# Graph layer: adjacency products, layer normalisation and hyperbolic linear transform, residual

A Trainium2 kernel in raw Bass, and a series of changes to it. Each change is traced through the code, then its result is given.

The kernel walks an 8192 × 8192 adjacency in 8 × 8 blocks, each split into eight chunks of 128 columns, and multiplies it first by the normalised input `h` (into `hacc`) and then by the tangent features `tan` (into `tacc`, in the last passes also into `hacc`). SP loads blocks into `raw`; ACT writes the rounded part `a_hi`, DVE the remainder `a_lo`, Pool the remainders of the feature operand, and PE adds three products per chunk and feature operand. Task 0 to 7 form row 0, where DVE, Pool and ACT also produce statistics, `rstd`/`shift` and the normalised blocks; later rows run the `mid` stages (residual, normalisation, hyperbolic linear map) between chunks, and the last passes run the `final` stages. Counting semaphores such as `hi_ready`, `lo_ready`, `wlo_ready` and `chunk_used` order chunks and staging across engines, with a ring of `SPLITS` = 4 slots for the split adjacency. Most small stages have their own per-row semaphore, and each has a fixed slot among the row's chunks or, on Pool, among its half-blocks.

## The inputs

The reference program's inputs, by name, type and shape:

~~~text
x: float32 [8192, 128]
adj: float32 [8192, 8192]
L0_gnn_h: float32 [8192, 128]
L1_gnn_weight: float32 [128, 128]
L1_gnn_bias: float32 [128]
~~~

## The kernel

This version passes the check below.

~~~python
from contextlib import ExitStack
import concourse.bass as bass
import numpy as np
from concourse import mybir
from concourse.alu_op_type import AluOpType as ALU
F32 = mybir.dt.float32
F32R = mybir.dt.float32r
ACT = mybir.ActivationFunctionType
AX = mybir.AxisListType
P = 128
N, F = 8192, 128
CH = 8
BLK = CH * P
NB = N // BLK
HALF = CH // 2
BANK = 512
BANKS = BLK // BANK
PAIR = 2
LOADS = CH // PAIR
SPLITS = 4
ALPHA = 0.1
LN_EPS = 1e-5
MIN_NORM = 1e-15
MAX_NORM = 1.0 - 0.004
ARTANH_MAX = float(np.float32(1.0 - 1e-7))
SERIES_BELOW = 0.25
SERIES = [1.0 / k for k in (13, 11, 9, 7, 5, 3)]
MID_ACT = {"normalise": (15, 16), "square": 17, "h2T": 20, "mx": 24, "ln1": 27, "tanh": 31, "square_v": 41, "ln2": 46}
MID_DVE = {"x1": 5, "stats": (7, 9), "xn": 19, "mx2": 26, "av": 37, "v": 39, "vn": 42, "tan": 53}
MID_PE = {"y": 1, "h2T": 14, "mx": 18}
MID_POOL = {"pre": 0, "rstd": 3, "xn": 5, "artanh1": 6, "mxn": 7, "ab": 8, "vn": 11, "c": 12}
FINAL_ACT = {"s": 7, "tanh1": 17, "ln": 21, "tanh2": 26}
FINAL_DVE = {"sn": 9, "r": 12, "rn": 15, "scale": 28, "out": 31}
FINAL_PE = {"s": 5}
FINAL_POOL = {"sn": 3, "series": 4, "nx": 5, "coef": 6}
SAVE = 2
SAVE_BEFORE, SAVE_SMALL = (0, 3), (3, 4)
def block_of(i, t):
    return (i + 3 * t + 2) % NB
def build(nc, x, adj, h0, wt, bias, out):
    with ExitStack() as ctx:
        def sb(name, shape, dt=F32):
            return ctx.enter_context(nc.sbuf_tensor(name, shape, dt))
        def sem(name):
            return ctx.enter_context(nc.semaphore(name))
        def psum(name, shape):
            return ctx.enter_context(nc.psum_tensor(name, shape, F32))
        x1_dram = nc.dram_tensor("x1_scratch", (NB, P, CH * F), F32, kind="Internal").ap()
        h = sb("h", [P, NB * CH * F])
        tan = sb("tan", [P, NB * CH * F])
        part = sb("part", [P, NB * BLK])
        raw = sb("raw", [P, CH, BLK])
        a_hi = sb("a_hi", [P, SPLITS, BLK], F32R)
        a_lo = sb("a_lo", [P, SPLITS, BLK], F32R)
        hw_hi = sb("hw_hi", [P, 2, HALF * F], F32R)
        hw_lo = sb("hw_lo", [P, 2, HALF * F], F32R)
        tw_hi = sb("tw_hi", [P, 2, HALF * F], F32R)
        tw_lo = sb("tw_lo", [P, 2, HALF * F], F32R)
        accT = sb("accT", [P, BLK])
        xin = sb("xin", [P, CH, F])
        h0in = sb("h0in", [P, CH, F])
        z = sb("z", [P, CH, F])
        v = sb("v", [P, CH, F])
        sq = sb("sq", [P, CH, F])
        ident = sb("ident", [P, P])
        zeros = sb("zeros", [P, P], mybir.dt.bfloat16)
        zmove = sb("zmove", [P, BANK], mybir.dt.bfloat16)
        w_sb = sb("w_sb", [P, F])
        hb = sb("hb", [P, 1, F])
        y2 = sb("y2", [P, 1])
        w_hb = sb("w_hb", [P, 1])
        bstat = sb("bstat", [P, CH, 6])
        mv = sb("mv", [P, CH, 2])
        def small(name):
            return sb(name, [P, CH])
        c_mhalf, c_minus, c_eps = (small(n) for n in ("c_mhalf", "c_minus", "c_eps"))
        rstd, shift, s_x, s_m, s_d, s_v = small("rstd"), small("shift"), small("s_x"), small("s_m"), small("s_d"), small("s_v")
        s_n, s_r = small("s_n"), small("s_r")
        lnp, lnm, tnh = small("lnp"), small("lnm"), small("tnh")
        arg, co_a, co_b, co_c = (small(n) for n in ("arg", "co_a", "co_b", "co_c"))
        xinv, mnorm, minv, vinv, sinv, rnorm, at_ = (small(n) for n in
                                                     ("xinv", "mnorm", "minv", "vinv", "sinv", "rnorm", "at"))
        T = [small(f"tmp{n}") for n in range(4)]
        hacc = psum("hacc", [P, BLK])
        tacc = psum("tacc", [P, BLK])
        pt = psum("pt", [P, CH, F])
        dots = psum("dots", [P, CH])
        const_in = sem("const_in")
        x_in = sem("x_in")
        adj_in = [sem(f"adj_in{q}") for q in range(LOADS)]
        rows_in = sem("rows_in")
        x1_in = sem("x1_in")
        stored = sem("stored")
        hi_ready = sem("hi_ready")
        lo_ready = sem("lo_ready")
        chunk_used = sem("chunk_used")
        whi_ready = sem("whi_ready")
        wlo_ready = sem("wlo_ready")
        h_ready = sem("h_ready")
        hacc_saved = sem("hacc_saved")
        acc_saved = sem("acc_saved")
        y_psum = sem("y_psum")
        pre_ready = sem("pre_ready")
        x1_ready = sem("x1_ready")
        h2_ready = sem("h2_ready")
        h2_squared = sem("h2_squared")
        xn_ready = sem("xn_ready")
        h2t_psum = sem("h2t_psum")
        h2t_ready = sem("h2t_ready")
        mx_psum = sem("mx_psum")
        mx_ready = sem("mx_ready")
        ln1_arg = sem("ln1_arg")
        ln1_ready = sem("ln1_ready")
        mx_sums = sem("mx_sums")
        tanh_arg = sem("tanh_arg")
        tanh_ready = sem("tanh_ready")
        a_ready, av_ready, bhb_ready = sem("a_ready"), sem("av_ready"), sem("bhb_ready")
        v_ready = sem("v_ready")
        v_squared = sem("v_squared")
        v_sum = sem("v_sum")
        ln2_arg = sem("ln2_arg")
        ln2_ready = sem("ln2_ready")
        c_ready = sem("c_ready")
        tan_ready = sem("tan_ready")
        stats_ready = sem("stats_ready")
        rstd_ready = sem("rstd_ready")
        s_psum = sem("s_psum")
        s_ready = sem("s_ready")
        r_squared, scaled = sem("r_squared"), sem("scaled")
        sn_ready, rn_ready = sem("sn_ready"), sem("rn_ready")
        f_arg1, f_tanh1 = sem("f_arg1"), sem("f_tanh1")
        f_arg2, f_ln = sem("f_arg2"), sem("f_ln")
        f_arg3, f_tanh2 = sem("f_arg3"), sem("f_tanh2")
        f_coef = sem("f_coef")
        out_ready = sem("out_ready")
        carried = sem("carried")
        pool_const = sem("pool_const")
        zero_ready = sem("zero_ready")
        b_sum, b_arg, b_tanh, b_coef, b_ready = (sem(f"bias_{n}") for n in ("sum", "arg", "tanh", "coef", "ready"))
        def wait_apart(eng, s, value):
            eng.wait_ge(s, value)
            if not isinstance(value, int):
                eng.sem_inc(carried)
        step_sems = {}
        def steps(eng, name):
            if name not in step_sems:
                step_sems[name] = sem("steps_" + name)
            s, n = step_sems[name], [0]
            eng.sem_clear(s)
            def step(ins):
                n[0] += 1
                ins.then_inc(s, 1)
                eng.wait_ge(s, n[0])
            return step
        def blk(i):
            return bass.ds(i * BLK, BLK)
        def half_blk(j, half):
            return bass.ds(j * BLK + half * (HALF * F), HALF * F)
        def flat(t3):
            return t3[:, :, :].rearrange("p c f -> p (c f)")
        def per_row(s):
            return s[:, :].rearrange("p (c o) -> p c o", o=1).to_broadcast([P, CH, F])
        rows_after_first = (1, NB)
        P2 = NB * NB
        PAIRS0 = P2 + NB
        PAIRS = (NB - 1) // 2
        LAST0 = PAIRS0 + PAIRS * NB
        LAST = NB // 2
        def small_row_block(p, t):
            return nc.s_assert_within(NB - 1 - p + t, 1, NB - 1,
                                      skip_runtime_bounds_check_because="that row has blocks t <= p only")
        def row_before(i, bank):
            return bass.ds((i - 1) * BLK + bank * BANK, BANK)
        def finals_of_pair(p, slot, final):
            if slot <= CH * NB // 2:
                final(2 * p + 1, slot, False)
            else:
                final(2 * p + 2, slot - CH * NB // 2, True)
        block = ctx.enter_context(nc.Block())
        @block.sync
        def _(sp):
            def load_block(i, j, task, waits=True):
                for q in range(LOADS):
                    if waits:
                        wait_apart(sp, lo_ready, (task - 1) * CH + (q + 1) * PAIR)
                    sp.dma_start(raw[:, q * PAIR:(q + 1) * PAIR, :].rearrange("p c n -> p (c n)"),
                                 adj[i, j, q]).then_inc(adj_in[q], 16)
            def load_rows(n):
                sp.dma_start(flat(xin), x[n - 1]).then_inc(rows_in, 16)
                sp.dma_start(flat(h0in), h0[n - 1]).then_inc(rows_in, 16)
            def store_x1(n):
                sp.wait_ge(x1_ready, n)
                sp.dma_start(x1_dram[n - 1], flat(xin)).then_inc(stored, 16)
            def x1_buffer(small):
                return z if small else xin
            def load_x1(row, small):
                sp.dma_start(flat(x1_buffer(small)), x1_dram[row]).then_inc(x1_in, 16)
            def store_out(n, row, small):
                wait_apart(sp, out_ready, n)
                sp.dma_start(out[row], flat(x1_buffer(small))).then_inc(stored, 16)
            def load_x(t):
                b = sp.snap((3 * t + 2) % NB) if not isinstance(t, int) else block_of(0, t)
                sp.dma_start(h[:, blk(b)], x[b]).then_inc(x_in, 16)
            load_x(0)
            load_block(0, block_of(0, 0), 0, waits=False)
            sp.wait_ge(x_in, 16)
            load_x(1)
            sp.dma_start(hb[:, 0, :], bias.to_broadcast([P, F])).then_inc(const_in, 16)
            sp.dma_start(w_sb[:, :], wt).then_inc(const_in, 16)
            with sp.Fori(1, NB - 1) as t:
                wait_apart(sp, x_in, 16 * t + 16)
                load_x(t + 1)
                load_block(0, sp.snap((3 * t + 2) % NB), t)
            load_block(0, block_of(0, NB - 1), NB - 1)
            with sp.Fori(*rows_after_first) as i:
                load_rows(i)
                for t in range(NB):
                    load_block(i, block_of(i, t), i * NB + t)
                    if t == 2:
                        store_x1(i)
                    if t == NB - 2:
                        sp.wait_ge(stored, 16 * i)
            load_rows(NB)
            for t in range(NB):
                load_block(0, t, P2 + t)
                if t == 2:
                    store_x1(NB)
            sp.wait_ge(stored, 16 * NB)
            def pair_rows(p, t):
                if t == 0:
                    wait_apart(sp, stored, 16 * (NB - 1) + 32 * p)
                    load_x1(p, False)
                if t == 1:
                    with sp.If(p >= 1):
                        row = nc.s_assert_within(NB - p, 1, NB - 1, skip_runtime_bounds_check_because="p >= 1")
                        store_out(2 * p, row, True)
                if t == 5:
                    wait_apart(sp, stored, 16 * NB + 32 * p)
                    store_out(2 * p + 1, p, False)
                    load_x1(NB - 1 - p, True)
            with sp.Fori(0, PAIRS) as p:
                for t in range(NB):
                    if t == 0:
                        load_block(NB - 1 - p, NB - 1 - p, PAIRS0 + p * NB + t)
                    elif t < PAIRS:
                        with sp.If(p >= t):
                            load_block(NB - 1 - p, small_row_block(p, t), PAIRS0 + p * NB + t)
                        with sp.Else():
                            load_block(p + 1, t, PAIRS0 + p * NB + t)
                    else:
                        load_block(p + 1, t, PAIRS0 + p * NB + t)
                    pair_rows(p, t)
            for t in range(NB - LAST):
                load_block(LAST, LAST + t, LAST0 + t)
                if t == 0:
                    sp.wait_ge(stored, 16 * (NB - 1) + 32 * PAIRS)
                    load_x1(LAST - 1, False)
                if t == 1:
                    store_out(2 * PAIRS, NB - PAIRS, True)
                if t == 2:
                    sp.wait_ge(stored, 16 * NB + 32 * PAIRS)
                    load_x1(LAST, True)
            store_out(NB - 1, LAST - 1, False)
            store_out(NB, LAST, True)
            sp.wait_ge(stored, 32 * NB)
        @block.scalar
        def _(act):
            def stage(j, half, use_h, use_t):
                last = None
                if use_h:
                    last = act.activation(hw_hi[:, half, :], h[:, half_blk(j, half)], ACT.Copy)
                if use_t:
                    last = act.activation(tw_hi[:, half, :], tan[:, half_blk(j, half)], ACT.Copy)
                last.then_inc(whi_ready, 1)
            def chunk(task, c, first=False):
                if c % PAIR == 0:
                    act.wait_ge(adj_in[c // PAIR], (task + 1) * 16)
                if not first or c >= SPLITS:
                    act.wait_ge(chunk_used, task * CH + c - SPLITS + 1)
                act.activation(a_hi[:, c % SPLITS, :], raw[:, c, :], ACT.Copy).then_inc(hi_ready, 1)
            def save_acc(i):
                act.wait_ge(chunk_used, i * NB * CH)
                act.activation(accT[:, 0:BANK], hacc[:, 0:BANK], ACT.Copy,
                               scale=1.0 - ALPHA).then_inc(hacc_saved, 1)
                act.activation(part[:, row_before(i, 0)], tacc[:, 0:BANK], ACT.Copy).then_inc(acc_saved, 1)
            def normalise(dst, src, n, signal, chunks=range(CH)):
                act.wait_ge(rstd_ready, n)
                last = None
                for c in chunks:
                    last = act.activation(dst[:, c, :], src[:, c, :], ACT.Relu, bias=shift[:, c:c + 1],
                                          scale=rstd[:, c:c + 1])
                if c == CH - 1:
                    last.then_inc(signal, 1)
            def norm_h(t, chunks=range(CH)):
                j = act.snap((3 * t + 2) % NB) if not isinstance(t, int) else block_of(0, t)
                hj = h[:, blk(j)].rearrange("p (c f) -> p c f", c=CH)
                normalise(hj, hj, t + 1, h_ready, chunks)
            def ln_pair(n, arg_sem, done_sem):
                act.wait_ge(arg_sem, n)
                act.activation(lnp[:, :], arg[:, :], ACT.Ln, bias=1.0, scale=1.0)
                act.activation(lnm[:, :], arg[:, :], ACT.Ln, bias=1.0, scale=-1.0).then_inc(done_sem, 1)
            def tanh(n, arg_sem, done_sem):
                act.wait_ge(arg_sem, n)
                act.activation(tnh[:, :], arg[:, :], ACT.Tanh).then_inc(done_sem, 1)
            def mid(n, slot):
                for q, place in enumerate(MID_ACT["normalise"]):
                    if slot == place:
                        normalise(z, xin, NB + n, h2_ready, range(q * HALF, (q + 1) * HALF))
                if slot == MID_ACT["square"]:
                    act.wait_ge(h2_ready, n)
                    act.activation(flat(sq), flat(z), ACT.Square).then_inc(h2_squared, 1)
                if slot == MID_ACT["h2T"]:
                    act.wait_ge(h2t_psum, n)
                    act.activation(accT[:, :], flat(pt), ACT.Copy).then_inc(h2t_ready, 1)
                if slot == MID_ACT["mx"]:
                    act.wait_ge(mx_psum, n)
                    act.activation(flat(sq), flat(pt), ACT.Square).then_inc(mx_ready, 1)
                if slot == MID_ACT["ln1"]:
                    ln_pair(n, ln1_arg, ln1_ready)
                if slot == MID_ACT["tanh"]:
                    tanh(n, tanh_arg, tanh_ready)
                if slot == MID_ACT["square_v"]:
                    act.wait_ge(v_ready, n)
                    act.activation(flat(sq), flat(v), ACT.Square).then_inc(v_squared, 1)
                if slot == MID_ACT["ln2"]:
                    ln_pair(n, ln2_arg, ln2_ready)
            def final(n, slot, small):
                if slot == FINAL_ACT["s"]:
                    act.wait_ge(s_psum, n)
                    act.activation(flat(sq), flat(pt), ACT.Square).then_inc(s_ready, 1)
                if slot == FINAL_ACT["tanh1"]:
                    tanh(n, f_arg1, f_tanh1)
                if slot == FINAL_ACT["ln"]:
                    ln_pair(n, f_arg2, f_ln)
                if slot == FINAL_ACT["tanh2"]:
                    tanh(n, f_arg3, f_tanh2)
            def first_row(t, norm, first=False):
                act.wait_ge(h_ready, t + 1)
                for c in range(CH):
                    if c % HALF == 0:
                        stage(block_of(0, t), c // HALF, True, False)
                    chunk(t, c, first)
                    if norm and c in (4, 5):
                        norm_h(t + 1, range((c - 4) * HALF, (c - 3) * HALF))
            norm_h(0)
            first_row(0, True, True)
            with act.Fori(1, NB - 1) as t:
                first_row(t, True)
            act.wait_ge(b_arg, 1)
            act.activation(tnh[:, 0:1], arg[:, 0:1], ACT.Tanh).then_inc(b_tanh, 1)
            first_row(NB - 1, False)
            with act.Fori(*rows_after_first) as i:
                for t in range(NB):
                    j, task = act.snap(block_of(i, t)), i * NB + t
                    def chunks(use_t):
                        for c in range(CH):
                            if use_t and c == 0:
                                act.wait_ge(tan_ready, i if t == NB - 1 else j + 1)
                            if c % HALF == 0:
                                stage(j, c // HALF, True, use_t)
                            if t == 0 and c == SAVE:
                                save_acc(i)
                            chunk(task, c)
                            mid(i, t * CH + c + 1)
                    if t == NB - 1:
                        chunks(True)
                    else:
                        with act.If(j < i):
                            chunks(True)
                        with act.Else():
                            chunks(False)
            for t in range(NB):
                act.wait_ge(tan_ready, NB if t == NB - 1 else NB - 1)
                for c in range(CH):
                    if c % HALF == 0:
                        stage(t, c // HALF, False, True)
                    if t == 0 and c == SAVE:
                        save_acc(NB)
                    chunk(P2 + t, c)
                    mid(NB, t * CH + c + 1)
            with act.Fori(0, PAIRS) as p:
                for t in range(NB):
                    def chunks(j):
                        for c in range(CH):
                            if c % HALF == 0:
                                stage(j, c // HALF, False, True)
                            chunk(PAIRS0 + p * NB + t, c)
                            finals_of_pair(p, t * CH + c + 1, final)
                    if t == 0:
                        chunks(NB - 1 - p)
                    elif t < PAIRS:
                        with act.If(p >= t):
                            chunks(small_row_block(p, t))
                        with act.Else():
                            chunks(t)
                    else:
                        chunks(t)
            for t in range(NB - LAST):
                for c in range(CH):
                    if c % HALF == 0:
                        stage(LAST + t, c // HALF, False, True)
                    chunk(LAST0 + t, c)
                    final(NB - 1, t * CH + c + 1, False)
            for slot in range(CH * LAST + 1):
                final(NB, slot, True)
        @block.vector
        def _(dve):
            def chunk(task, c):
                dve.wait_ge(hi_ready, task * CH + c + 1)
                dve.tensor_tensor(a_lo[:, c % SPLITS, :], raw[:, c, :],
                                  a_hi[:, c % SPLITS, :].bitcast(F32), ALU.subtract).then_inc(lo_ready, 1)
            def save_acc(i):
                dve.wait_ge(chunk_used, i * NB * CH)
                dve.tensor_scalar(accT[:, BANK:BLK], hacc[:, BANK:BLK], 1.0 - ALPHA, None,
                                  ALU.mult).then_inc(hacc_saved, 1)
                dve.tensor_copy(part[:, row_before(i, 1)], tacc[:, BANK:BLK]).then_inc(acc_saved, 1)
            def save_sum(blocks, row, acc):
                wait_apart(dve, chunk_used, blocks * CH)
                dve.tensor_tensor(accT[:, :], acc[:, :], part[:, blk(row)], ALU.add).then_inc(acc_saved, 1)
            def stats(src, chunks=range(CH)):
                step = steps(dve, "stats")
                last = None
                for c in chunks:
                    last = dve.bn_stats(bstat[:, c, :], src[:, c, :])
                step(last)
                for c in chunks:
                    last = dve.bn_aggr(mv[:, c, :], bstat[:, c, :])
                if c == CH - 1:
                    last.then_inc(stats_ready, 1)
            def row_sums(dst, src):
                return dve.tensor_reduce(dst[:, :], src[:, :, :], AX.X, ALU.add)
            def stats_h(t, chunks=range(CH)):
                wait_apart(dve, x_in, 16 * (t + 1))
                j = dve.snap((3 * t + 2) % NB) if not isinstance(t, int) else block_of(0, t)
                stats(h[:, blk(j)].rearrange("p (c f) -> p c f", c=CH), chunks)
            def mid(n, slot):
                if slot == MID_DVE["x1"]:
                    dve.wait_ge(pre_ready, n)
                    dve.wait_ge(y_psum, n)
                    dve.tensor_tensor(xin[:, :, :], pt[:, :, :], xin[:, :, :], ALU.add).then_inc(x1_ready, 1)
                for q, place in enumerate(MID_DVE["stats"]):
                    if slot == place:
                        wait_apart(dve, x1_ready, n)
                        stats(xin, range(q * HALF, (q + 1) * HALF))
                if slot == MID_DVE["xn"]:
                    dve.wait_ge(h2_squared, n)
                    row_sums(s_x, sq).then_inc(xn_ready, 1)
                if slot == MID_DVE["mx2"]:
                    dve.wait_ge(mx_ready, n)
                    dve.tensor_copy(s_d[:, :], dots[:, :])
                    row_sums(s_m, sq).then_inc(mx_sums, 1)
                if slot == MID_DVE["av"]:
                    dve.wait_ge(a_ready, n)
                    dve.tensor_tensor(v[:, :, :], pt[:, :, :], per_row(co_a), ALU.mult).then_inc(av_ready, 1)
                if slot == MID_DVE["v"]:
                    dve.wait_ge(av_ready, n)
                    dve.wait_ge(bhb_ready, n)
                    dve.tensor_tensor(v[:, :, :], v[:, :, :], sq[:, :, :], ALU.add).then_inc(v_ready, 1)
                if slot == MID_DVE["vn"]:
                    dve.wait_ge(v_squared, n)
                    row_sums(s_v, sq).then_inc(v_sum, 1)
                if slot == MID_DVE["tan"]:
                    dve.wait_ge(c_ready, n)
                    tj = tan[:, blk(n - 1)].rearrange("p (c f) -> p c f", c=CH)
                    dve.tensor_tensor(tj, v[:, :, :], per_row(co_c), ALU.mult).then_inc(tan_ready, 1)
            def final(n, slot, small):
                x1 = z if small else xin
                if slot == FINAL_DVE["sn"]:
                    dve.wait_ge(s_ready, n)
                    row_sums(s_n, sq).then_inc(sn_ready, 1)
                if slot == FINAL_DVE["r"]:
                    dve.scalar_tensor_tensor(h0in[:, :, :], pt[:, :, :], 0.0, sq[:, :, :],
                                             ALU.is_gt, ALU.mult).then_inc(r_squared, 1)
                if slot == FINAL_DVE["rn"]:
                    dve.wait_ge(r_squared, n)
                    row_sums(s_r, h0in).then_inc(rn_ready, 1)
                if slot == FINAL_DVE["scale"]:
                    dve.wait_ge(f_coef, n)
                    dve.scalar_tensor_tensor(v[:, :, :], pt[:, :, :], 0.0, per_row(co_c),
                                             ALU.max, ALU.mult).then_inc(scaled, 1)
                if slot == FINAL_DVE["out"]:
                    dve.wait_ge(scaled, n)
                    dve.wait_ge(x1_in, 16 * n)
                    dve.tensor_tensor(x1[:, :, :], x1[:, :, :], v[:, :, :], ALU.add).then_inc(out_ready, 1)
            def first_row(t, norm):
                for c in range(CH):
                    chunk(t, c)
                    if norm and c < 2:
                        stats_h(t + 1, range(c * HALF, (c + 1) * HALF))
            stats_h(0)
            first_row(0, True)
            step = steps(dve, "bias")
            dve.wait_ge(const_in, 32)
            step(dve.tensor_tensor(sq[:, 0, :], hb[:, 0, :], hb[:, 0, :], ALU.mult))
            dve.tensor_reduce(s_n[:, 0:1], sq[:, 0, :], AX.X, ALU.add).then_inc(b_sum, 1)
            with dve.Fori(1, NB - 1) as t:
                first_row(t, True)
            step = steps(dve, "hb")
            dve.wait_ge(b_coef, 1)
            step(dve.tensor_scalar(hb[:, 0, :], hb[:, 0, :], co_c[:, 0:1], None, ALU.mult))
            step(dve.tensor_tensor(sq[:, 0, :], hb[:, 0, :], hb[:, 0, :], ALU.mult))
            dve.tensor_reduce(y2[:, 0:1], sq[:, 0, :], AX.X, ALU.add)
            step(dve.tensor_tensor(sq[:, 1, :], hb[:, 0, :], w_sb[:, :], ALU.mult))
            dve.tensor_reduce(w_hb[:, 0:1], sq[:, 1, :], AX.X, ALU.add).then_inc(b_ready, 1)
            first_row(NB - 1, False)
            with dve.Fori(*rows_after_first) as i:
                for t in range(NB):
                    for c in range(CH):
                        if t == 0 and c == SAVE:
                            save_acc(i)
                        chunk(i * NB + t, c)
                        mid(i, t * CH + c + 1)
            for t in range(NB):
                for c in range(CH):
                    if t == 0 and c == SAVE:
                        save_acc(NB)
                    chunk(P2 + t, c)
                    mid(NB, t * CH + c + 1)
            with dve.Fori(0, PAIRS) as p:
                for t in range(NB):
                    for c in range(CH):
                        if (t, c) == SAVE_BEFORE:
                            save_sum(PAIRS0 + p * NB, p, tacc)
                        if (t, c) == SAVE_SMALL:
                            save_sum(PAIRS0 + p * (NB + 1) + 1, NB - 1 - p, hacc)
                        chunk(PAIRS0 + p * NB + t, c)
                        finals_of_pair(p, t * CH + c + 1, final)
            for t in range(NB - LAST):
                for c in range(CH):
                    if (t, c) == SAVE_BEFORE:
                        save_sum(LAST0, LAST - 1, tacc)
                    chunk(LAST0 + t, c)
                    final(NB - 1, t * CH + c + 1, False)
            save_sum(LAST0 + NB - LAST, LAST, hacc)
            for slot in range(CH * LAST + 1):
                final(NB, slot, True)
        @block.gpsimd
        def _(pool):
            def stage(j, task, half, use_h, use_t):
                wait_apart(pool, whi_ready, task * 2 + half + 1)
                last = None
                if use_h:
                    last = pool.tensor_tensor(hw_lo[:, half, :], h[:, half_blk(j, half)],
                                              hw_hi[:, half, :].bitcast(F32), ALU.subtract)
                if use_t:
                    last = pool.tensor_tensor(tw_lo[:, half, :], tan[:, half_blk(j, half)],
                                              tw_hi[:, half, :].bitcast(F32), ALU.subtract)
                last.then_inc(wlo_ready, 1)
            def arithmetic(name, w=CH):
                step = steps(pool, name)
                def end(ins, done):
                    if done is None:
                        step(ins)
                    else:
                        ins.then_inc(done, 1)
                def tt(o, a, b, op, done=None):
                    end(pool.tensor_tensor(o[:, 0:w], a[:, 0:w], b[:, 0:w], op), done)
                def ts(o, a, s1, op1, s2=None, op2=None, done=None):
                    if op2 is None:
                        end(pool.tensor_scalar(o[:, 0:w], a[:, 0:w], s1, None, op1), done)
                    else:
                        end(pool.tensor_scalar(o[:, 0:w], a[:, 0:w], s1, s2, op1, op2), done)
                def mul(o, a, b, done=None):
                    tt(o, a, b, ALU.mult, done)
                def power(o, a, exponent, done=None):
                    tt(o, a, exponent, ALU.pow, done)
                def norms(inverse, norm, squares, norm_done=None):
                    ts(inverse, squares, MIN_NORM * MIN_NORM, ALU.max)
                    mnorm_sq = T[3]
                    ts(mnorm_sq, squares, MIN_NORM * MIN_NORM, ALU.max)
                    power(inverse, inverse, c_mhalf)
                    mul(norm, mnorm_sq, inverse, norm_done)
                return tt, ts, mul, power, norms
            series_sum, mask = T[0], T[1]
            def series(ops):
                tt, ts, mul, power, norms = ops
                ts(mask, arg, SERIES_BELOW, ALU.is_lt)
                square = T[2]
                mul(square, arg, arg)
                ts(series_sum, square, SERIES[0], ALU.mult, SERIES[1], ALU.add)
                for k in SERIES[2:]:
                    mul(series_sum, series_sum, square)
                    ts(series_sum, series_sum, k, ALU.add)
                mul(series_sum, series_sum, square)
                ts(series_sum, series_sum, 1.0, ALU.add)
                mul(series_sum, series_sum, arg)
            def artanh(ops, o):
                tt, ts, mul, power, norms = ops
                tt(o, lnp, lnm, ALU.subtract)
                ts(o, o, 0.5, ALU.mult)
                tt(series_sum, series_sum, o, ALU.subtract)
                mul(series_sum, series_sum, mask)
                tt(o, o, series_sum, ALU.add)
            def inverse_std(n):
                tt, ts, mul, power, norms = arithmetic("inverse_std")
                wait_apart(pool, stats_ready, n)
                step = steps(pool, "eps")
                step(pool.tensor_tensor(rstd[:, :], mv[:, :, 1], c_eps[:, :], ALU.add))
                power(rstd, rstd, c_mhalf)
                step(pool.tensor_tensor(shift[:, :], mv[:, :, 0], rstd[:, :], ALU.mult))
                ts(shift, shift, -1.0, ALU.mult, done=rstd_ready)
            def mid(n, at):
                if at == MID_POOL["pre"]:
                    step = steps(pool, "pre")
                    wait_apart(pool, rows_in, 32 * n)
                    step(pool.tensor_scalar(h0in[:, :, :], h0in[:, :, :], ALPHA, 0.0, ALU.mult, ALU.add))
                    pool.tensor_tensor(xin[:, :, :], h0in[:, :, :], xin[:, :, :], ALU.add).then_inc(pre_ready, 1)
                if at == MID_POOL["rstd"]:
                    inverse_std(NB + n)
                if at == MID_POOL["xn"]:
                    tt, ts, mul, power, norms = arithmetic("xn")
                    wait_apart(pool, xn_ready, n)
                    norms(xinv, mnorm, s_x)
                    ts(arg, mnorm, ARTANH_MAX, ALU.min, done=ln1_arg)
                if at == MID_POOL["artanh1"]:
                    ops = arithmetic("artanh1")
                    wait_apart(pool, ln1_ready, n)
                    series(ops)
                    artanh(ops, at_)
                    ops[2](xinv, at_, xinv)
                if at == MID_POOL["mxn"]:
                    tt, ts, mul, power, norms = arithmetic("mxn")
                    wait_apart(pool, mx_sums, n)
                    norms(minv, mnorm, s_m)
                    mul(arg, xinv, mnorm, done=tanh_arg)
                if at == MID_POOL["ab"]:
                    tt, ts, mul, power, norms = arithmetic("ab")
                    norm, r, xy, den = tnh, minv, T[0], T[1]
                    wait_apart(pool, tanh_ready, n)
                    ts(norm, tnh, MAX_NORM, ALU.min)
                    mul(r, norm, minv)
                    mul(norm, norm, norm)
                    step = steps(pool, "den")
                    step(pool.tensor_scalar(den[:, :], norm[:, :], y2[:, 0:1], None, ALU.mult))
                    mul(xy, r, s_d)
                    ts(xy, xy, 2.0, ALU.mult, 1.0, ALU.add)
                    tt(den, den, xy, ALU.add)
                    ts(den, den, MIN_NORM, ALU.max)
                    power(den, den, c_minus)
                    step(pool.tensor_scalar(xy[:, :], xy[:, :], y2[:, 0:1], None, ALU.add))
                    mul(xy, xy, r)
                    mul(co_a, xy, den, done=a_ready)
                    ts(norm, norm, -1.0, ALU.mult, 1.0, ALU.add)
                    mul(co_b, norm, den)
                    pool.tensor_tensor(sq[:, :, :], hb[:, :, :].to_broadcast([P, CH, F]), per_row(co_b),
                                       ALU.mult).then_inc(bhb_ready, 1)
                if at == MID_POOL["vn"]:
                    tt, ts, mul, power, norms = arithmetic("vn")
                    wait_apart(pool, v_sum, n)
                    norms(vinv, mnorm, s_v)
                    ts(arg, mnorm, MAX_NORM, ALU.min, done=ln2_arg)
                if at == MID_POOL["c"]:
                    ops = arithmetic("c")
                    wait_apart(pool, ln2_arg, n)
                    series(ops)
                    wait_apart(pool, ln2_ready, n)
                    artanh(ops, at_)
                    ops[2](co_c, at_, vinv, done=c_ready)
            def final(n, at, small):
                if at == FINAL_POOL["sn"]:
                    tt, ts, mul, power, norms = arithmetic("sn")
                    wait_apart(pool, sn_ready, n)
                    norms(sinv, arg, s_n, norm_done=f_arg1)
                    wait_apart(pool, rn_ready, n)
                    norms(xinv, rnorm, s_r)
                if at == FINAL_POOL["series"]:
                    ops = arithmetic("series")
                    wait_apart(pool, f_tanh1, n)
                    wait_apart(pool, f_arg1, n)
                    ops[1](arg, tnh, MAX_NORM, ALU.min, done=f_arg2)
                    wait_apart(pool, f_arg2, n)
                    series(ops)
                if at == FINAL_POOL["nx"]:
                    ops = arithmetic("nx")
                    tt, ts, mul, power, norms = ops
                    wait_apart(pool, f_ln, n)
                    artanh(ops, at_)
                    mul(co_a, at_, sinv)
                    mul(rnorm, rnorm, co_a)
                    ts(rnorm, rnorm, MIN_NORM, ALU.max)
                    ts(arg, rnorm, 1.0, ALU.mult, done=f_arg3)
                    power(rnorm, rnorm, c_minus)
                    mul(co_a, co_a, rnorm)
                if at == FINAL_POOL["coef"]:
                    tt, ts, mul, power, norms = arithmetic("coef")
                    wait_apart(pool, f_tanh2, n)
                    ts(tnh, tnh, MAX_NORM, ALU.min)
                    mul(co_c, tnh, co_a, done=f_coef)
            step = steps(pool, "const")
            step(pool.memset(c_mhalf[:, :], -0.5))
            step(pool.memset(c_eps[:, :], LN_EPS))
            step(pool.memset(c_minus[:, :], -1.0))
            pool.memset(zeros[:, :], 0.0).then_inc(zero_ready, 1)
            pool.memset(zmove[:, :], 0.0).then_inc(zero_ready, 1)
            inverse_std(1)
            step(pool.memset(ident[:, :], 0.0))
            pool.affine_select(out=ident[:, :], in_=ident[:, :], compare_op=ALU.not_equal, fill=1.0,
                               base=0, pattern=[[-1, P]], channel_multiplier=1).then_inc(pool_const, 1)
            def first_row(t, norm):
                for half in range(2):
                    stage((3 * t + 2) % NB, t, half, True, False)
                    if norm and half == 0:
                        inverse_std(t + 2)
            first_row(0, True)
            with pool.Fori(1, NB - 1) as t:
                first_row(t, True)
            tt, ts, mul, power, norms = arithmetic("bias", 1)
            pool.wait_ge(b_sum, 1)
            norms(xinv, arg, s_n, norm_done=b_arg)
            pool.wait_ge(b_tanh, 1)
            ts(co_a, tnh, MAX_NORM, ALU.min)
            mul(co_c, co_a, xinv, done=b_coef)
            first_row(NB - 1, False)
            pool.wait_ge(b_ready, 1)
            with pool.Fori(*rows_after_first) as i:
                for t in range(NB):
                    j, task = pool.snap(block_of(i, t)), i * NB + t
                    def halves(use_t):
                        for half in range(2):
                            stage(j, task, half, True, use_t)
                            mid(i, 2 * t + half)
                    if t == NB - 1:
                        halves(True)
                    else:
                        with pool.If(j < i):
                            halves(True)
                        with pool.Else():
                            halves(False)
            for t in range(NB):
                for half in range(2):
                    stage(t, P2 + t, half, False, True)
                    mid(NB, 2 * t + half)
            with pool.Fori(0, PAIRS) as p:
                for t in range(NB):
                    def halves(j):
                        for half in range(2):
                            stage(j, PAIRS0 + p * NB + t, half, False, True)
                            at = 2 * t + half
                            if at < NB:
                                final(2 * p + 1, at, False)
                            else:
                                final(2 * p + 2, at - NB, True)
                    if t == 0:
                        halves(NB - 1 - p)
                    elif t < PAIRS:
                        with pool.If(p >= t):
                            halves(small_row_block(p, t))
                        with pool.Else():
                            halves(t)
                    else:
                        halves(t)
            for t in range(NB - LAST):
                for half in range(2):
                    stage(LAST + t, LAST0 + t, half, False, True)
                    final(NB - 1, 2 * t + half, False)
            for at in range(NB):
                final(NB, at, True)
        @block.tensor
        def _(pe):
            def product(acc, w_hi, w_lo, half, c, start):
                slot, w = c % SPLITS, bass.ts(c % HALF, F)
                last = None
                for n, (ws, a) in enumerate(((w_hi, a_hi), (w_lo, a_hi), (w_hi, a_lo))):
                    for b in range(BANKS):
                        last = pe.matmul(acc[:, bass.ts(b, BANK)], ws[:, half, w], a[:, slot, bass.ts(b, BANK)],
                                         start=start and n == 0, stop=False, skip_group_check=True)
                return last
            def chunk(task, c, use_h, use_t, start_h=False, acc=tacc, start=False, row=None):
                if c % HALF == 0:
                    pe.wait_ge(wlo_ready, task * 2 + c // HALF + 1)
                pe.wait_ge(lo_ready, task * CH + c + 1)
                last = None
                if use_h:
                    last = product(hacc, hw_hi, hw_lo, c // HALF, c, start_h and c == 0)
                if row is not None:
                    pe.wait_ge(acc_saved, 2 * row)
                    zero_tacc()
                if use_t:
                    last = product(acc, tw_hi, tw_lo, c // HALF, c, start and c == 0)
                last.then_inc(chunk_used, 1)
            def zero_tacc():
                for b in range(BANKS):
                    pe.matmul(tacc[:, bass.ts(b, BANK)], zeros[:, :], zmove[:, :], start=True, stop=False,
                              skip_group_check=True)
            def transpose(src, signal):
                last = None
                for c in range(CH):
                    last = pe.transpose(pt[:, c, :], src(c), ident[:, :])
                last.then_inc(signal, 1)
            def mid(n, slot):
                if slot == MID_PE["y"]:
                    transpose(lambda c: accT[:, bass.ts(c, P)], y_psum)
                if slot == MID_PE["h2T"]:
                    pe.wait_ge(h2_ready, n)
                    transpose(lambda c: z[:, c, :], h2t_psum)
                if slot == MID_PE["mx"]:
                    pe.wait_ge(h2t_ready, n)
                    last = None
                    for c in range(CH):
                        pe.matmul(pt[:, c, :], accT[:, bass.ts(c, P)], w_sb[:, :], start=True, stop=True)
                        last = pe.matmul(dots[:, c:c + 1], accT[:, bass.ts(c, P)], w_hb[:, :], start=True, stop=True)
                    last.then_inc(mx_psum, 1)
            def final(n, slot, small):
                if slot == FINAL_PE["s"]:
                    transpose(lambda c: accT[:, bass.ts(c, P)], s_psum)
            pe.wait_ge(zero_ready, 2)
            pe.wait_ge(pool_const, 1)
            zero_tacc()
            for c in range(CH):
                chunk(0, c, True, False, start_h=True)
            pe.wait_ge(const_in, 32)
            with pe.Fori(1, NB) as t:
                for c in range(CH):
                    chunk(t, c, True, False)
            with pe.Fori(*rows_after_first) as i:
                pe.wait_ge(hacc_saved, 2 * i)
                for t in range(NB):
                    j, task = pe.snap(block_of(i, t)), i * NB + t
                    def chunks(use_t):
                        for c in range(CH):
                            chunk(task, c, True, use_t, start_h=t == 0, row=i if (t, c) == (0, 0) else None)
                            mid(i, t * CH + c + 1)
                    if t == NB - 1:
                        chunks(True)
                    else:
                        with pe.If(j < i):
                            chunks(True)
                        with pe.Else():
                            chunks(False)
            pe.wait_ge(acc_saved, 2 * NB)
            zero_tacc()
            for t in range(NB):
                for c in range(CH):
                    chunk(P2 + t, c, False, True)
                    mid(NB, t * CH + c + 1)
            with pe.Fori(0, PAIRS) as p:
                for t in range(NB):
                    def chunks(acc):
                        if t == 0:
                            wait_apart(pe, acc_saved, 2 * NB + 2 * p)
                        for c in range(CH):
                            chunk(PAIRS0 + p * NB + t, c, False, True, acc=acc, start=t == 0)
                            finals_of_pair(p, t * CH + c + 1, final)
                        if t == 0:
                            wait_apart(pe, acc_saved, 2 * NB + 2 * p + 1)
                            zero_tacc()
                    if t == 0:
                        chunks(hacc)
                    elif t < PAIRS:
                        with pe.If(p >= t):
                            chunks(hacc)
                        with pe.Else():
                            chunks(tacc)
                    else:
                        chunks(tacc)
            pe.wait_ge(acc_saved, 2 * NB + 2 * PAIRS)
            for t in range(NB - LAST):
                for c in range(CH):
                    chunk(LAST0 + t, c, False, True, acc=hacc, start=t == 0)
                    final(NB - 1, t * CH + c + 1, False)
            pe.wait_ge(acc_saved, 2 * NB + 2 * PAIRS + 2)
            final(NB, FINAL_PE["s"], True)
def kernel(x, adj, L0_gnn_h, L1_gnn_weight, L1_gnn_bias):
    import concourse.bacc as bacc
    from concourse.bass_utils import run_bass_kernel_spmd
    def rows(a):
        return np.ascontiguousarray(a).reshape(NB, P, CH * F)
    blocks = np.asarray(adj).reshape(NB, P, CH, NB, P, LOADS, PAIR).transpose(0, 3, 5, 4, 6, 2, 1)
    arrays = {
        "x": rows(x),
        "adj": np.ascontiguousarray(blocks).reshape(NB, NB, LOADS, P, PAIR * BLK),
        "h0": rows(L0_gnn_h),
        "wt": np.ascontiguousarray(np.asarray(L1_gnn_weight).T),
        "bias": np.ascontiguousarray(L1_gnn_bias).reshape(1, F),
    }
    nc = bacc.Bacc("TRN2", target_bir_lowering=False, num_devices=1)
    args = [nc.dram_tensor(n, a.shape, F32, kind="ExternalInput").ap() for n, a in arrays.items()]
    out = nc.dram_tensor("out", (NB, P, CH * F), F32, kind="ExternalOutput").ap()
    build(nc, *args, out)
    r = run_bass_kernel_spmd(nc, [arrays], core_ids=[0])
    return r.results[0]["out"].reshape(N, F)
~~~

## The check

Each version is built for the chip and then run in the instruction-level simulator with its race detector on. The run must end, and the outputs must be finite and agree with the reference within bounds. A version can fail by a data race (a PSUM bank conflict among them), a semaphore race, a deadlock, NaN or inf, wrong values, a read of memory that it has not written, or a refusal by the build. The simulator fills memory that was never written with NaN and refuses most reads of bytes that still belong to an earlier tile.

## Change 1, to the kernel above

~~~diff
--- before.py
+++ after.py
@@ -15,7 +15,7 @@
 HALF = CH // 2
 BANK = 512
 BANKS = BLK // BANK
-PAIR = 2
+PAIR = 1
 LOADS = CH // PAIR
 SPLITS = 4
 ALPHA = 0.1
@@ -33,6 +33,7 @@
 FINAL_DVE = {"sn": 9, "r": 12, "rn": 15, "scale": 28, "out": 31}
 FINAL_PE = {"s": 5}
 FINAL_POOL = {"sn": 3, "series": 4, "nx": 5, "coef": 6}
+NORM_H, STATS_H = (1, 5), (1, 5)
 SAVE = 2
 SAVE_BEFORE, SAVE_SMALL = (0, 3), (3, 4)
 def block_of(i, t):
@@ -179,8 +180,8 @@
         block = ctx.enter_context(nc.Block())
         @block.sync
         def _(sp):
-            def load_block(i, j, task, waits=True):
-                for q in range(LOADS):
+            def load_block(i, j, task, waits=True, loads=range(LOADS)):
+                for q in loads:
                     if waits:
                         wait_apart(sp, lo_ready, (task - 1) * CH + (q + 1) * PAIR)
                     sp.dma_start(raw[:, q * PAIR:(q + 1) * PAIR, :].rearrange("p c n -> p (c n)"),
@@ -202,15 +203,19 @@
                 b = sp.snap((3 * t + 2) % NB) if not isinstance(t, int) else block_of(0, t)
                 sp.dma_start(h[:, blk(b)], x[b]).then_inc(x_in, 16)
             load_x(0)
-            load_block(0, block_of(0, 0), 0, waits=False)
+            load_block(0, block_of(0, 0), 0, waits=False, loads=range(1))
             sp.wait_ge(x_in, 16)
             load_x(1)
+            load_block(0, block_of(0, 0), 0, waits=False, loads=range(1, LOADS))
+            sp.wait_ge(x_in, 32)
+            load_x(2)
             sp.dma_start(hb[:, 0, :], bias.to_broadcast([P, F])).then_inc(const_in, 16)
             sp.dma_start(w_sb[:, :], wt).then_inc(const_in, 16)
-            with sp.Fori(1, NB - 1) as t:
-                wait_apart(sp, x_in, 16 * t + 16)
-                load_x(t + 1)
+            with sp.Fori(1, NB - 2) as t:
+                wait_apart(sp, x_in, 16 * t + 32)
+                load_x(t + 2)
                 load_block(0, sp.snap((3 * t + 2) % NB), t)
+            load_block(0, block_of(0, NB - 2), NB - 2)
             load_block(0, block_of(0, NB - 1), NB - 1)
             with sp.Fori(*rows_after_first) as i:
                 load_rows(i)
@@ -340,8 +345,9 @@
                     if c % HALF == 0:
                         stage(block_of(0, t), c // HALF, True, False)
                     chunk(t, c, first)
-                    if norm and c in (4, 5):
-                        norm_h(t + 1, range((c - 4) * HALF, (c - 3) * HALF))
+                    if norm and c in NORM_H:
+                        q = NORM_H.index(c)
+                        norm_h(t + 1, range(q * HALF, (q + 1) * HALF))
             norm_h(0)
             first_row(0, True, True)
             with act.Fori(1, NB - 1) as t:
@@ -431,6 +437,8 @@
                 return dve.tensor_reduce(dst[:, :], src[:, :, :], AX.X, ALU.add)
             def stats_h(t, chunks=range(CH)):
                 wait_apart(dve, x_in, 16 * (t + 1))
+                if not isinstance(t, int) or t > 0:
+                    wait_apart(dve, rstd_ready, t)
                 j = dve.snap((3 * t + 2) % NB) if not isinstance(t, int) else block_of(0, t)
                 stats(h[:, blk(j)].rearrange("p (c f) -> p c f", c=CH), chunks)
             def mid(n, slot):
@@ -485,16 +493,19 @@
             def first_row(t, norm):
                 for c in range(CH):
                     chunk(t, c)
-                    if norm and c < 2:
-                        stats_h(t + 1, range(c * HALF, (c + 1) * HALF))
+                    if norm and c in STATS_H:
+                        q = STATS_H.index(c)
+                        stats_h(t + 2, range(q * HALF, (q + 1) * HALF))
             stats_h(0)
+            stats_h(1)
             first_row(0, True)
             step = steps(dve, "bias")
             dve.wait_ge(const_in, 32)
             step(dve.tensor_tensor(sq[:, 0, :], hb[:, 0, :], hb[:, 0, :], ALU.mult))
             dve.tensor_reduce(s_n[:, 0:1], sq[:, 0, :], AX.X, ALU.add).then_inc(b_sum, 1)
-            with dve.Fori(1, NB - 1) as t:
+            with dve.Fori(1, NB - 2) as t:
                 first_row(t, True)
+            first_row(NB - 2, False)
             step = steps(dve, "hb")
             dve.wait_ge(b_coef, 1)
             step(dve.tensor_scalar(hb[:, 0, :], hb[:, 0, :], co_c[:, 0:1], None, ALU.mult))
@@ -699,11 +710,17 @@
             def first_row(t, norm):
                 for half in range(2):
                     stage((3 * t + 2) % NB, t, half, True, False)
-                    if norm and half == 0:
-                        inverse_std(t + 2)
-            first_row(0, True)
-            with pool.Fori(1, NB - 1) as t:
+                    if norm and half == 1:
+                        wait_apart(pool, h_ready, t + 2)
+                        inverse_std(t + 3)
+            stage(block_of(0, 0), 0, 0, True, False)
+            inverse_std(2)
+            stage(block_of(0, 0), 0, 1, True, False)
+            wait_apart(pool, h_ready, 2)
+            inverse_std(3)
+            with pool.Fori(1, NB - 2) as t:
                 first_row(t, True)
+            first_row(NB - 2, False)
             tt, ts, mul, power, norms = arithmetic("bias", 1)
             pool.wait_ge(b_sum, 1)
             norms(xinv, arg, s_n, norm_done=b_arg)
@@ -772,9 +789,6 @@
                 last = None
                 if use_h:
                     last = product(hacc, hw_hi, hw_lo, c // HALF, c, start_h and c == 0)
-                if row is not None:
-                    pe.wait_ge(acc_saved, 2 * row)
-                    zero_tacc()
                 if use_t:
                     last = product(acc, tw_hi, tw_lo, c // HALF, c, start and c == 0)
                 last.then_inc(chunk_used, 1)
@@ -813,12 +827,13 @@
                 for c in range(CH):
                     chunk(t, c, True, False)
             with pe.Fori(*rows_after_first) as i:
-                pe.wait_ge(hacc_saved, 2 * i)
+                pe.wait_ge(acc_saved, 2 * i)
+                zero_tacc()
                 for t in range(NB):
                     j, task = pe.snap(block_of(i, t)), i * NB + t
                     def chunks(use_t):
                         for c in range(CH):
-                            chunk(task, c, True, use_t, start_h=t == 0, row=i if (t, c) == (0, 0) else None)
+                            chunk(task, c, True, use_t, start_h=t == 0)
                             mid(i, t * CH + c + 1)
                     if t == NB - 1:
                         chunks(True)
~~~

The change loads `adj` one chunk per DMA, takes first-row statistics two blocks ahead, respaces normalisation, and clears `tacc` at row start after `acc_saved`. Two things are to be checked: whether each `stats_h` overwrites `mv` only after `inverse_std` has read the previous block's values, and whether `inverse_std` overwrites `rstd` and `shift` only after `norm_h` has used them, with no circular wait.

`rstd_ready` rises on the last instruction of `inverse_std(n)`, behind two `step` waits that complete the reads of `mv[:, :, 1]` and `mv[:, :, 0]`. Block t − 1 is statistic number t, read by `inverse_std(t)`. Both halves of `stats_h(t)` pass `wait_apart(dve, rstd_ready, t)` before writing `bstat` or `mv`, so the previous block has been read.

`inverse_std(t + 3)` follows `wait_apart(pool, h_ready, t + 2)`, a count raised by chunk 7 of `norm_h(t + 1)` at c = 5; the half at c = 1 is earlier in ScalarE's strict FIFO (the Trainium skill, "PSUM — Partial Sum Buffer"). `inverse_std(2)` follows `whi_ready` 1, which ACT raises after `h_ready` 1. So `rstd` and `shift` are free each time.

No circle forms: Pool's end of task t needs ACT's and DVE's c = 5 of task t; ACT's c = 1 of task t and DVE's `stats_h(t + 2)` themselves ask of Pool only `inverse_std(t + 2)`, from Pool's task t − 1, or for t = 0 from between Pool's two stages of task 0. Row 0's counts end at eight. `tacc` is cleared after `acc_saved` 2·i, one increment per copied bank.

Verdict: it passes the check.

Result: the version passed the check.

## Change 2, to the kernel above

~~~diff
--- before.py
+++ after.py
@@ -493,8 +493,7 @@
             dve.wait_ge(const_in, 32)
             step(dve.tensor_tensor(sq[:, 0, :], hb[:, 0, :], hb[:, 0, :], ALU.mult))
             dve.tensor_reduce(s_n[:, 0:1], sq[:, 0, :], AX.X, ALU.add).then_inc(b_sum, 1)
-            with dve.Fori(1, NB - 1) as t:
-                first_row(t, True)
+            first_row(0, True)
             step = steps(dve, "hb")
             dve.wait_ge(b_coef, 1)
             step(dve.tensor_scalar(hb[:, 0, :], hb[:, 0, :], co_c[:, 0:1], None, ALU.mult))
@@ -502,6 +501,8 @@
             dve.tensor_reduce(y2[:, 0:1], sq[:, 0, :], AX.X, ALU.add)
             step(dve.tensor_tensor(sq[:, 1, :], hb[:, 0, :], w_sb[:, :], ALU.mult))
             dve.tensor_reduce(w_hb[:, 0:1], sq[:, 1, :], AX.X, ALU.add).then_inc(b_ready, 1)
+            with dve.Fori(1, NB - 1) as t:
+                first_row(t, True)
             first_row(NB - 1, False)
             with dve.Fori(*rows_after_first) as i:
                 for t in range(NB):
~~~

The change moves DVE's first-row loop after the "hb" bias computation and puts a `first_row(0, True)` call where the loop stood. Two things are to be checked: whether Pool can reach its `b_coef` increment without chunks that DVE produces only after its `b_coef` wait, and whether DVE splits each first-row task exactly once so that `lo_ready` and `stats_ready` match their waiters' counts.

Pool raises `b_coef` after its loop `pool.Fori(1, NB - 1)`, which runs tasks 1 to 6. Iteration 2 calls `inverse_std(4)` and waits for `stats_ready` 4. DVE arrives at `dve.wait_ge(b_coef, 1)` having raised `stats_ready` three times: block 0 once and block 1 in each of two `first_row(0, True)` calls. The next statistics sit in DVE's loop behind that wait, so DVE waits for Pool and Pool for DVE: a deadlock, if the run got there.

It breaks earlier, because the repeated call precedes the `b_coef` wait in DVE's stream. The first call's `chunk(0, 0)` and `chunk(0, 1)` raise `lo_ready` to 2, and SP's task 1 load with q = 0 waits for exactly (1 − 1)·8 + 2 = 2. It then rewrites `raw[:, 0:2, :]` and takes `adj_in[0]` to 32.

The second `chunk(0, 0)` waits for `hi_ready` 1, already met, and neither that count nor the first call's `hi_ready` 8 asks more of `adj_in[0]` than 16. Its subtraction reads `raw[:, 0, :]` with nothing ordering it against the task 1 transfer: a data race on `raw`.

Verdict: it fails with a data race.

Result: the version failed with a data race.

~~~text
RaceCondition: Single-core race (core 0)
READ(raw) without proper synchronization with prior op WRITE(raw) that updates adj_in0 to 32, but this READ only waited on adj_in0 >= 16. The prior op is SDMA packets on HWDGE queue of SP (qSPDynamicHW) engines 0,1,2,3,4,5,6,7,8,9,10,11,12,13,14,15 (#9 on engine 0).
Prior Instruction I-109 :  SP DMACopy out=[dt.float32@raw_set:[[8192, 128], [1, 2048]], R64[SP_bcreg0_lo:SP_bcreg0_hi]] in=[dt.float32@adj_set:R[SP_tmp_107][[2048, 128], [1, 2048]], R64[SP_bcreg0_lo:SP_bcreg0_hi]] queue=qSPDynamicHW mode=Copy oob_is_err=True cce_op=AluOpType.bypass single_packet=False ant_dge_precooked=True  update:S[adj_in0]+=16
[cut]
~~~

## Change 3, on top of change 1

~~~diff
--- before.py
+++ after.py
@@ -33,7 +33,7 @@
 FINAL_DVE = {"sn": 9, "r": 12, "rn": 15, "scale": 28, "out": 31}
 FINAL_PE = {"s": 5}
 FINAL_POOL = {"sn": 3, "series": 4, "nx": 5, "coef": 6}
-NORM_H, STATS_H = (1, 5), (1, 5)
+NORM_H, STATS_H = (2, 3), (2, 3)
 SAVE = 2
 SAVE_BEFORE, SAVE_SMALL = (0, 3), (3, 4)
 def block_of(i, t):
@@ -437,8 +437,6 @@
                 return dve.tensor_reduce(dst[:, :], src[:, :, :], AX.X, ALU.add)
             def stats_h(t, chunks=range(CH)):
                 wait_apart(dve, x_in, 16 * (t + 1))
-                if not isinstance(t, int) or t > 0:
-                    wait_apart(dve, rstd_ready, t)
                 j = dve.snap((3 * t + 2) % NB) if not isinstance(t, int) else block_of(0, t)
                 stats(h[:, blk(j)].rearrange("p (c f) -> p c f", c=CH), chunks)
             def mid(n, slot):
@@ -497,6 +495,7 @@
                         q = STATS_H.index(c)
                         stats_h(t + 2, range(q * HALF, (q + 1) * HALF))
             stats_h(0)
+            dve.wait_ge(rstd_ready, 1)
             stats_h(1)
             first_row(0, True)
             step = steps(dve, "bias")
@@ -789,6 +788,9 @@
                 last = None
                 if use_h:
                     last = product(hacc, hw_hi, hw_lo, c // HALF, c, start_h and c == 0)
+                if row is not None:
+                    pe.wait_ge(acc_saved, 2 * row)
+                    zero_tacc()
                 if use_t:
                     last = product(acc, tw_hi, tw_lo, c // HALF, c, start and c == 0)
                 last.then_inc(chunk_used, 1)
@@ -827,13 +829,12 @@
                 for c in range(CH):
                     chunk(t, c, True, False)
             with pe.Fori(*rows_after_first) as i:
-                pe.wait_ge(acc_saved, 2 * i)
-                zero_tacc()
+                pe.wait_ge(hacc_saved, 2 * i)
                 for t in range(NB):
                     j, task = pe.snap(block_of(i, t)), i * NB + t
                     def chunks(use_t):
                         for c in range(CH):
-                            chunk(task, c, True, use_t, start_h=t == 0)
+                            chunk(task, c, True, use_t, start_h=t == 0, row=i if (t, c) == (0, 0) else None)
                             mid(i, t * CH + c + 1)
                     if t == NB - 1:
                         chunks(True)
~~~

The change sets `NORM_H` and `STATS_H` to (2, 3), replaces the `rstd_ready` wait inside `stats_h` with one before `stats_h(1)`, and moves `zero_tacc` back inside PE's `chunk`. Two things are to be checked: whether `tacc` is cleared only after both its banks are copied to `part`, and whether `stats_h(t + 2)` writes `mv` only after `inverse_std(t + 2)` has read it.

ACT copies `tacc[:, 0:BANK]` and DVE `tacc[:, BANK:BLK]`, and each copy raises `acc_saved`. PE's `zero_tacc` sits in `chunk` at (0, 0) behind `pe.wait_ge(acc_saved, 2 * row)`. Of PE, both copies await only the earlier rows' `i * NB * CH` chunks, so the count arrives, and both banks are saved before the clear.

In task 0, DVE calls `stats_h(2)` at c = 2, having waited for `hi_ready` 3 and `x_in` 48. The `bn_aggr` reads of block 1's `bstat` are announced by `stats_ready` 2, then `inverse_std(2)`, then `rstd_ready` 2. ACT waits for that in `norm_h(1, ...)` at c = 2, after chunk 2 has already raised `hi_ready` to 3; the first `hi_ready` value to carry it is 4. The `steps` wait in `stats_h(1)` covers only its `bn_stats`.

So the `bn_stats` for block 2, chunk 0, writes `bstat[:, 0, :]` unsynchronised with block 1's `bn_aggr` read of it: a data race. The same call's `bn_aggr` would next overwrite `mv` while Pool's `inverse_std(2)` is unordered against it, a fault for the chip too, but `bstat` is written first.

Verdict: it fails with a data race.

Result: the version failed with a data race.

~~~text
RaceCondition: Single-core race (core 0)
WRITE(bstat) without proper synchronization with prior op READ(bstat) which is DVE instruction #25, but this WRITE is only synchronized with DVE instructions through #24.
Prior Instruction I-4240 : DVE BNStatsAggregate wait:S[steps_stats]>=1 out=[dt.float32@mv_set:[[16, 128], [1, 2]]] in=[dt.float32@bstat_set:[[48, 128], [1, 6]]] 
Current Instruction I-4256 : DVE BNStats out=[dt.float32@bstat_set:[[48, 128], [1, 6]]] in=[dt.float32@h_set:[[8192, 128], [1, 128]]] 
~~~
